# A change to a kernel

A Trainium2 kernel in raw Bass. Each change is traced through the code before it is run; then its result is given, and at the end why.

## The inputs

From the reference program:

~~~python
kernel_name = 'mk_gnn_resnorm_d4_gnn_r8_24d7ff'
~~~

The reference program's inputs, by name, type and shape:

~~~text
x: float32 [512, 512]
src: int32 [16384]
dst: int32 [16384]
edge_attr_4: float32 [16384, 4]
edge_attr_8: float32 [16384, 8]
L0_gnn_W: float32 [8, 64, 512]
L0_gnn_a: float32 [8, 128]
L1_gnn_Wq: float32 [512, 2048]
L1_gnn_bq: float32 [2048]
L1_gnn_Wk: float32 [512, 2048]
L1_gnn_bk: float32 [2048]
L1_gnn_Wv: float32 [512, 2048]
L1_gnn_bv: float32 [2048]
L1_gnn_Wskip: float32 [512, 2048]
L1_gnn_bskip: float32 [2048]
L1_gnn_Wlin: float32 [2048, 512]
L1_gnn_blin: float32 [512]
L1_gnn_gamma: float32 [512]
L1_gnn_beta: float32 [512]
L2_gnn_W_up0: float32 [128, 128]
L2_gnn_W_up1: float32 [128, 128]
L2_gnn_W_mlp1: float32 [8, 64]
L2_gnn_W_mlp2: float32 [64, 64]
L2_gnn_W_mlp3: float32 [64, 64]
L2_gnn_W_mlp4: float32 [64, 512]
L2_gnn_W_out0: float32 [256, 128]
L2_gnn_W_out1: float32 [256, 128]
L3_gnn_W1: float32 [512, 1024]
L3_gnn_att_src1: float32 [4, 256]
L3_gnn_att_dst1: float32 [4, 256]
L3_gnn_b1: float32 [1024]
L3_gnn_W2: float32 [1024, 1024]
L3_gnn_att_src2: float32 [4, 256]
L3_gnn_att_dst2: float32 [4, 256]
L3_gnn_b2: float32 [1024]
L3_gnn_fcW: float32 [1024, 512]
L3_gnn_fcb: float32 [512]
~~~

## The kernel

This version passes the check below. Parts that the changes do not touch are left out, as marked.

~~~python
from contextlib import ExitStack
import concourse.bass as bass
from concourse import mybir
F32 = mybir.dt.float32
F32R = mybir.dt.float32r
BF16 = mybir.dt.bfloat16
F16 = mybir.dt.float16
I32 = mybir.dt.int32
U32 = mybir.dt.uint32
ALU = mybir.AluOpType
ACT = mybir.ActivationFunctionType
AX = mybir.AxisListType
P = 128
N = 512
D = 512
E = 16384
NB = N // P
KB = D // P
ET = E // P
UNIT = 4 * P
NU = E // UNIT + NB - 1
REC = 16
NEG = -1.0e30
# ... lines 24 to 28 left out
MUL = 128
HID = 64
SILU_2MOM = 1.679177
SPLIT_PASSES = ((0, 0), (0, 1), (1, 0))
class Steps:
    def __init__(self, eng, sem, turn=0, per_turn=0):
        self.eng, self.sem, self.base, self.n, self.per_turn = eng, sem, turn * per_turn, 0, per_turn
    def link(self, instruction):
        self.mark(instruction)
        self.wait()
    def mark(self, instruction):
        instruction.then_inc(self.sem, 1)
        self.n += 1
    def wait(self):
        self.eng.wait_ge(self.sem, self.base + self.n)
    def done(self):
        assert self.n == self.per_turn, self.n
def graph_kernel(nc, x, src, dst, ea, ef, w0, a0, wq, bq, wk, bk, wv, bv, wskip, bskip, wlin, blin, gamma, beta,
# ... lines 47 to 49 left out
    with ctx:
        def sem(name):
            return ctx.enter_context(nc.semaphore(name))
        def sb(name, shape, dt=F32, where=ctx):
            return where.enter_context(nc.sbuf_tensor(name, shape, dt))
        ps = [ctx.enter_context(nc.psum_tensor(f"bank{b}", [P, 512], F32)) for b in range(8)]
        records = nc.dram_tensor("records", [(NU + 1) * UNIT, REC], F32)
        xup_dram = nc.dram_tensor("xup_dram", [N, 4 * MUL], F32)
        ident = sb("ident", [P, P])
        ones = sb("ones", [P, P])
        iota = sb("iota", [P, N])
# ... lines 61 to 69 left out
        s_stage = [sem(f"s_stage{b}") for b in range(2)]
        s_wh, s_split = sem("s_wh"), sem("s_split")
        s_b1 = sem("s_load_bias1")
        s_gate_dve, s_gate_pool, s_gate_sp = sem("s_gate_dve"), sem("s_gate_pool"), sem("s_gate_sp")
        def psum4(b):
            return ps[b][:, :].rearrange("p (c n) -> p c n", c=4)
        def layernorm(dve, s, s_var, s_std, src_t, dst_t):
            for c in range(NB):
                s.mark(dve.bn_stats(ln_stat[:, c, :], src_t[:, c, :]))
            s.wait()
            for c in range(NB):
                s.mark(dve.bn_aggr(ln_mv[:, c, :], ln_stat[:, c, :]))
            s.wait()
            dve.tensor_scalar(ln_std[:, :], ln_mv[:, :, 1], EPS, None, ALU.add).then_inc(s_var, 1)
# ... lines 84 to 88 left out
            s.wait()
# ... lines 90 to 93 left out
        wA, wB, wC = ([sb(f"w{n}{part}", [P, KB, D], F32R, lay1) for part in ("_hi", "_lo")] for n in "ABC")
# ... lines 95 to 108 left out
        def split_weights(pool, i, job):
            half, turn = job % 2, i * (3 - job % 2) + job // 2
            w = (wA, wB, wC, wA, wB)[job]
            pool.wait_ge(s_stage[half], turn * 16 + 16)
            pool.sem_inc(s_gate_pool, 1)
            pool.tensor_copy(w[0][:, :, :], stage[:, half, :, :]).then_inc(s_wh, 1)
            pool.wait_ge(s_wh, i * 5 + job + 1)
            pool.sem_inc(s_gate_pool, 1)
            pool.tensor_tensor(w[1][:, :, :], stage[:, half, :, :], w[0][:, :, :].bitcast(F32), ALU.subtract)\
                .then_inc(s_split, 1)
        with ExitStack() as c0:
# ... lines 120 to 160 left out
            s_idx, s_att, s_x, s_w0, s_a0, s_fill = (sem(n) for n in ("s_idx", "s_att", "s_x", "s_w0", "s_a0", "s_fill"))
            s_const, s_ident, s_iota, s_tot, s_off = (sem(n) for n in ("s_const", "s_ident", "s_iota", "s_tot", "s_off"))
            s_loc, s_pos, s_rec, s_cp = (sem(n) for n in ("s_loc", "s_pos", "s_rec", "s_cp"))
            s_sent = [sem(f"s_sent{b}") for b in range(2)]
            s_fillset, s_oh, s_ohfree, s_cnt, s_cs = (sem(n) for n in ("s_fillset", "s_oh", "s_ohfree", "s_cnt", "s_cs"))
            s_t0, s_t0c, s_xh, s_xhc, s_zero = (sem(n) for n in ("s_t0", "s_t0c", "s_xh", "s_xhc", "s_zero"))
            s_mT, s_mTc = sem("s_mT"), sem("s_mTc")
            s_v0, s_diag, s_sjb, s_ts, s_em, s_ex = (sem(n) for n in ("s_v0", "s_diag", "s_sjb", "s_ts", "s_em", "s_ex"))
            s_nm, s_xT, s_xTc, s_o, s_y, s_vl0 = (sem(n) for n in ("s_nm", "s_xT", "s_xTc", "s_o", "s_y", "s_vl0"))
            s_ln0, s_ln0r, s_lnx0, s_xT0, s_xT0c = (sem(n) for n in ("s_ln0", "s_ln0r", "s_lnx0", "s_xT0", "s_xT0c"))
            with nc.Block() as block:
# ... lines 172 to 195 left out
                def _(pool):
                    pool.iota(iota_i[:, :], pattern=[[1, N]], base=0, channel_multiplier=0).then_inc(s_iota, 1)
# ... lines 198 to 209 left out
                    pool.tensor_copy(rec[:, :, 12].bitcast(I32), src_i[:, :]).then_inc(s_rec, 1)
# ... lines 211 to 218 left out
                    def send(i, first):
                        for b in range(2):
                            if not first:
                                pool.wait_ge(s_sent[b], i * 64)
                            pool.tensor_copy(rbuf[:, b, :, :], rec[:, bass.ds(i * 8 + b * 4, 4), :]).then_inc(s_cp, 1)
                            pool.tensor_copy(ibuf[:, b, :], pos_i[:, bass.ds(i * 8 + b * 4, 4)]).then_inc(s_cp, 1)
                            pool.wait_ge(s_cp, i * 4 + b * 2 + 2)
                            pool.sem_inc(s_gate_pool, 1)
# ... lines 227 to 246 left out
                def _(pe):
# ... lines 248 to 272 left out
                    for c in range(NB):
                        pe.matmul(ps[4 + c][:, :], zero_b[:, 0:P], zero_b[:, :], start=True, stop=False,
                                  skip_group_check=True)
# ... lines 276 to 284 left out
                    for c in range(NB):
                        mm = pe.matmul(ps[4 + c][:, :], zero_b[:, 0:P], zero_b[:, :], start=False, stop=True,
                                       skip_group_check=True)
# ... lines 288 to 318 left out
                def _(act):
# ... lines 320 to 322 left out
                    for n in range(2 * KB):
                        act.wait_ge(s_t0, n + 1)
                        t = xT if n < KB else w0T
                        act.activation(t[:, n % KB, :], ps[n % 2][:, :], ACT.Copy).then_inc(s_t0c, 1)
                    for c in range(NB):
                        act.wait_ge(s_xh, c + 1)
                        act.activation(xh[:, c, :], ps[c % 2][:, :], ACT.Copy).then_inc(s_xhc, 1)
                    with act.Fori(0, H0) as h:
                        act.wait_ge(s_sjb, h + 1)
                        def tsum_step(c):
                            act.wait_ge(s_em, h * 4 + c + 1)
                            act.activation(tsum[:, c % 2, :], ps[0][:, :], ACT.Identity,
                                           bias=sij[:, 1, c, bass.ds(h, 1)]).then_inc(s_ts, 1)
# ... lines 336 to 339 left out
                        def evac_step(c):
                            act.wait_ge(s_xT, h * 4 + c + 1)
                            act.wait_ge(s_o, h * 4 + c + 1)
                            act.activation(exT[:, c % 2, :, :].rearrange("p g n -> p (g n)"), ps[2 + c % 2][:, :],
                                           ACT.Copy).then_inc(s_xTc, 1)
# ... lines 345 to 357 left out
                    for k in range(KB):
                        act.wait_ge(s_xT0, k + 1)
                        act.activation(xT[:, k, :], ps[k % 2][:, :], ACT.Copy).then_inc(s_xT0c, 1)
                @block.vector
                def _(dve):
# ... lines 363 to 378 left out
                    s.wait()
# ... lines 380 to 382 left out
                    s.wait()
# ... lines 384 to 395 left out
                    s.wait()
# ... lines 397 to 405 left out
                    with dve.Fori(0, ET // 4) as i:
                        for k in range(4):
# ... lines 408 to 410 left out
                            dve.tensor_scalar(ohs[:, k, :], iota_h[:, :], src_f[:, bass.ds(i * 4 + k, 1)], None,
                                              ALU.is_equal).then_inc(s_oh, 1)
                    dve.wait_ge(s_xhc, NB)
                    dve.wait_ge(s_a0, 32)
                    for c in range(NB):
                        for j in range(2):
                            s.mark(dve.tensor_tensor(prod[:, j, :], xh[:, c, :], a_b[:, j, :, :].rearrange("p h f -> p (h f)"), ALU.mult))
                        s.wait()
# ... lines 419 to 421 left out
                        s.wait()
# ... lines 423 to 425 left out
                    s.wait()
                    for c in range(NB):
                        ins = dve.tensor_scalar(nomask[:, c, :], count[:, c, :], 0.0, NEG, ALU.is_equal, ALU.mult)
                    ins.then_inc(s_cs, 1)
# ... lines 430 to 436 left out
                    with dve.Fori(0, H0) as h:
                        v = Steps(dve, s_vl0, h, 12)
                        dve.wait_ge(s_ts, h * 4 + 4)
                        dve.tensor_tensor(diag[:, :, :], ident[:, None, :].to_broadcast([P, NB, P]),
                                          sij[:, 0, :, bass.ds(h, 1)].to_broadcast([P, NB, P]), ALU.mult).then_inc(s_diag, 1)
                        def score(c):
                            dve.wait_ge(s_ts, h * 4 + c + 5)
                            dve.sem_inc(s_gate_dve, 1)
                            dve.tensor_tensor_reduce(esc[:, c % 2, :], tsum[:, c % 2, :], maskT[:, c, :], 1.0, -3.0e38,
                                                     ALU.mult, ALU.max, emx[:, c % 2:c % 2 + 1]).then_inc(s_em, 1)
# ... lines 447 to 452 left out
                            dve.tensor_scalar(nmx[:, c:c + 1], nmx[:, c:c + 1], -1.0, None, ALU.mult).then_inc(s_nm, 1)
                        def result(c):
# ... lines 455 to 457 left out
                            dve.scalar_tensor_tensor(y0[:, c, bass.ds(h * F0, F0)], ps[4 + c % 2][:, 0:F0],
                                                     rinv[:, c:c + 1], xs[:, c, bass.ds(h * F0, F0)],
                                                     ALU.mult, ALU.add).then_inc(s_y, 1)
# ... lines 461 to 472 left out
        with ExitStack() as c1:
# ... lines 474 to 491 left out
            s_bv, s_bTp, s_bT, s_xs1 = (sem(n) for n in ("s_bv", "s_bTp", "s_bT", "s_xs1"))
            s_full, s_free, s_hi, s_nm1, s_e1, s_c1, s_n1 = (sem(n) for n in ("s_full", "s_free", "s_hi", "s_nm1", "s_e1", "s_c1", "s_n1"))
            s_vt, s_vlo, s_xl, s_d1, s_h1v, s_xlast = (sem(n) for n in ("s_vt", "s_vlo", "s_xl", "s_d1", "s_h1v", "s_xlast"))
            s_ln1a, s_ln1ar, s_ln1b, s_ln1br = (sem(n) for n in ("s_ln1a", "s_ln1ar", "s_ln1b", "s_ln1br"))
# ... lines 496 to 498 left out
            with nc.Block() as block:
# ... lines 500 to 525 left out
                def _(pe):
# ... lines 527 to 536 left out
                    def product(bank, left, lcols, right, start=True, stop=True):
                        for k in range(KB):
                            for n, (a, b) in enumerate(SPLIT_PASSES):
                                mm = pe.matmul(bank, left[a][:, k, lcols], right[b][:, k, :],
                                               start=(start and k == 0 and n == 0),
                                               stop=(stop and k == KB - 1 and n == len(SPLIT_PASSES) - 1),
                                               skip_group_check=True)
# ... lines 544 to 584 left out
                    for c in range(NB):
                        for k in range(KB):
                            for part in range(2):
                                mm = pe.matmul(ps[c][:, k * P:(k + 1) * P], xa_s[part][:, k, c * P:(c + 1) * P], ident_r[:, :],
                                               start=False, stop=(k == KB - 1 and part == 1), skip_group_check=True)
                    mm.then_inc(s_xlast, 1)
                @block.scalar
                def _(act):
                    act.activation(xT_s[0][:, :, :], xT[:, :, :], ACT.Copy).then_inc(s_xs1, 1)
                    act.activation(ident_r[:, :], ident[:, :], ACT.Copy).then_inc(s_bT, 1)
                    act.wait_ge(s_bTp, 1)
                    act.activation(bT[:, :, :].rearrange("p a b -> p (a b)"), ps[4][:, 0:48], ACT.Copy).then_inc(s_bT, 1)
                    act.wait_ge(s_bT, 2)
                    with act.Fori(0, H1) as i:
                        h = act.snap((H1 - 1) - i)
                        for j, (t, base) in enumerate(((q_or_v, GQ), (k_or_p, GK))):
                            for c in range(KB):
                                act.wait_ge(s_full, i * GROUPS + base + c + 2)
                                act.activation(t[0][:, c, :], ps[4 + c][:, :], ACT.Identity,
                                               bias=bT[:, j, bass.ds(h * KB + c, 1)]).then_inc(s_hi, 1)
                        def scaled(c):
                            act.wait_ge(s_c1, i * 4 + c + 3)
                            act.activation(pn1[:, c, :], pc1[:, c % 2, :], ACT.Copy, scale=ri1[:, c:c + 1])\
                               .then_inc(s_n1, 1)
                        for c in range(NB):
                            act.wait_ge(s_nm1, i * 4 + c + 1)
                            act.wait_ge(s_c1, i * 4 + c + 1)
                            act.activation(pr1[:, c % 2, :], sm1[:, c % 2, :], ACT.Exp, bias=nm1[:, c:c + 1],
                                           scale=SCALE1).then_inc(s_e1, 1)
# ... lines 614 to 616 left out
                        for c in range(NB):
                            act.wait_ge(s_vt, i * 4 + c + 1)
                            act.activation(q_or_v[0][:, c, :], vt1[:, c % 2, :], ACT.Copy).then_inc(s_hi, 1)
                        for c in range(NB):
                            act.wait_ge(s_full, i * GROUPS + GT + c + 2)
                            act.activation(k_or_p[0][:, :, c * P:(c + 1) * P], psum4(4 + c), ACT.Copy).then_inc(s_hi, 1)
                        for c in range(KB):
                            act.wait_ge(s_full, i * GROUPS + GA + c + 2)
                            act.activation(xa_s[0][:, c, :], ps[4 + c][:, :], ACT.Identity,
                                           bias=bT[:, 2, bass.ds(h * KB + c, 1)]).then_inc(s_hi, 1)
# ... lines 627 to 629 left out
                def _(dve):
# ... lines 631 to 635 left out
                    dve.tensor_tensor(xT_s[1][:, :, :], xT[:, :, :], xT_s[0][:, :, :].bitcast(F32), ALU.subtract)\
                       .then_inc(s_xs1, 1)
                    dve.wait_ge(s_bT, 2)
                    with dve.Fori(0, H1) as i:
                        h = dve.snap((H1 - 1) - i)
                        v = Steps(dve, s_d1, i, 12)
                        def low(t, base, hi_base, bias):
                            for c in range(KB):
                                dve.wait_ge(s_hi, i * 20 + hi_base + c + 1)
                                dve.sem_inc(s_gate_dve, 1)
                                dve.scalar_tensor_tensor(t[1][:, c, :], ps[4 + c][:, :], bT[:, bias, bass.ds(h * KB + c, 1)],
                                                         t[0][:, c, :].bitcast(F32), ALU.add, ALU.subtract).then_inc(s_free, 1)
                        low(q_or_v, GQ, HQ, 0)
                        low(k_or_p, GK, HK, 1)
                        def score(c):
# ... lines 651 to 653 left out
                            dve.tensor_tensor_reduce(sm1[:, c % 2, :], ps[4 + c][:, :], nomask[:, c, :], 1.0, -3.0e38,
                                                     ALU.add, ALU.max, mx1[:, c:c + 1]).then_inc(s_free, 1)
                            dve.wait_ge(s_free, i * GROUPS + GS + c + 5)
                            dve.tensor_scalar(nm1[:, c:c + 1], mx1[:, c:c + 1], -SCALE1, None, ALU.mult).then_inc(s_nm1, 1)
                        def weigh(c):
# ... lines 659 to 661 left out
                            v.link(dve.tensor_tensor_reduce(pc1[:, c % 2, :], pr1[:, c % 2, :], count[:, c, :], 1.0, 0.0,
                                                            ALU.mult, ALU.add, dn1[:, c:c + 1]))
                            v.link(dve.tensor_scalar(dn1[:, c:c + 1], dn1[:, c:c + 1], 1.0e-30, None, ALU.max))
                            v.link(dve.reciprocal(ri1[:, c:c + 1], dn1[:, c:c + 1]))
# ... lines 666 to 674 left out
                        v.done()
                        dve.wait_ge(s_bv, 16)
                        def v_low(c):
                            dve.wait_ge(s_hi, i * 20 + HV + c + 1)
                            dve.tensor_tensor(q_or_v[1][:, c, :], vt1[:, c % 2, :], q_or_v[0][:, c, :].bitcast(F32),
                                              ALU.subtract).then_inc(s_vlo, 1)
                        for c in range(NB):
# ... lines 682 to 686 left out
                            dve.tensor_tensor(vt1[:, c % 2, :], ps[4 + c][:, :], bvb[:, bass.ds(h, 1), :].rearrange("p a c -> p (a c)"),
                                              ALU.add).then_inc(s_vt, 1)
# ... lines 689 to 692 left out
                        for c in range(NB):
                            dve.wait_ge(s_hi, i * 20 + HT + c + 1)
                            dve.tensor_tensor(k_or_p[1][:, :, c * P:(c + 1) * P], psum4(4 + c),
                                              k_or_p[0][:, :, c * P:(c + 1) * P].bitcast(F32), ALU.subtract).then_inc(s_free, 1)
                        low(xa_s, GA, HA, 2)
                    s = Steps(dve, s_h1v)
                    dve.wait_ge(s_xlast, 1)
                    for c in range(NB):
                        s.mark(dve.tensor_copy(h1[:, c, :], ps[c][:, :]))
                    s.wait()
                    layernorm(dve, s, s_ln1a, s_ln1ar, h1, h1)
                    for c in range(NB):
                        s.mark(dve.tensor_tensor(h1[:, c, :], h1[:, c, :], gamma_b[:, :], ALU.mult))
                    s.wait()
                    for c in range(NB):
                        s.mark(dve.tensor_tensor(h1[:, c, :], h1[:, c, :], beta_b[:, :], ALU.add))
                    s.wait()
                    for c in range(NB):
                        s.mark(dve.tensor_tensor(h1[:, c, :], h1[:, c, :], xs[:, c, :], ALU.add))
                    s.wait()
                    layernorm(dve, s, s_ln1b, s_ln1br, h1, xs)
        lay1.close()
        lay3 = ExitStack()
        w31_sb = sb("w31_sb", [P, KB, W3], F32, lay3)
        w32_sb = sb("w32_sb", [P, W3 // P, W3], F32, lay3)
        fcw_sb = sb("fcw_sb", [P, W3 // P, D], F32, lay3)
        fcb_b = sb("fcb_b", [P, D], F32, lay3)
        b3row = sb("b3row", [W3 // P, 2, P], F32, lay3)
        s_w3 = [sem(f"s_w3_{n}") for n in range(3)]
        s_b3 = sem("s_b3")
        with ExitStack() as c2:
            def t2(name, shape, dt=F32):
                return sb(name, shape, dt, c2)
# ... lines 726 to 733 stand in the diff
            rb = t2("rb", [P, 2, 4, REC])
            sg = t2("sg", [P, 2, 4, 4 * MUL])
# ... lines 736 to 752 stand in the diff
            assert NU == 2 * LOOPS + 1
            with nc.Block() as block:
                @block.sync
                def _(sp):
                    sp.dma_start(wup[:, 0, :], wup0).then_inc(s_w2, 16)
# ... lines 758 to 765 stand in the diff
                        sp.wait_ge(s_msg, u * 4 + 4)
                        sp.sem_inc(s_gate_sp, 1)
                        sp.dma_start(rb[:, b, :, :], records.ap()[bass.ds(u * UNIT, UNIT), :].rearrange("(p t) k -> p t k", p=P))\
                            .then_inc(s_rl[b], 16)
                    load(0, 0)
                    load(1, 1)
                    sp.wait_ge(s_upc, NB)
                    sp.dma_start(xup_dram.ap().rearrange("(c p) d -> p c d", p=P), xup[:, :, :]).then_inc(s_xup, 16)
                    sp.dma_start(w31_sb[:, :, :], w31.rearrange("(k p) c -> p k c", p=P)).then_inc(s_w3[0], 16)
                    sp.dma_start(w32_sb[:, :, :], w32.rearrange("(k p) c -> p k c", p=P)).then_inc(s_w3[1], 16)
                    sp.dma_start(fcw_sb[:, :, :], fcw.rearrange("(k p) c -> p k c", p=P)).then_inc(s_w3[2], 16)
                    sp.dma_start(fcb_b[:, :], fcb.partition_broadcast(P)).then_inc(s_b3, 16)
                    sp.dma_start(b3row[:, 0, :], b31.rearrange("(c p) -> c p", p=P)).then_inc(s_b3, 16)
                    sp.dma_start(b3row[:, 1, :], b32.rearrange("(c p) -> c p", p=P)).then_inc(s_b3, 16)
                    with sp.Fori(0, LOOPS) as j:
                        load(j * 2 + 2, 0)
# ... lines 782 to 804 stand in the diff
                        for c in range(NB):
                            part = xs[:, c, 0:MUL] if m == 0 else xs[:, c, MUL + m - 1:D:3]
                            mm = pe.transpose(ps[m % 2][:, c * P:(c + 1) * P], part, ident[:, :])
                        mm.then_inc(s_uT, 1)
                    pe.wait_ge(s_uTc, 4)
                    for c in range(NB):
                        if c >= 2:
                            pe.wait_ge(s_upc, c - 1)
                        for m in range(4):
                            mm = pe.matmul(ps[2 + c % 2][:, m * MUL:(m + 1) * MUL], uT[:, m, c * P:(c + 1) * P],
                                           wup[:, min(m, 1), :], start=True, stop=True)
                        mm.then_inc(s_up, 1)
                    pe.wait_ge(s_upc, NB)
                    def edge_mlp(u, turn, b, step):
                        if step == 0:
                            pe.wait_ge(s_rl[b], turn * 16 + 16)
# ... lines 821 to 857 stand in the diff
                    weights(0, 0, 0)
# ... lines 859 to 870 stand in the diff
                            pe.wait_ge(s_mT2c, m - 1)
                        for g in range(NB):
                            col = (g * 8 + m) * MUL
                            mm = pe.transpose(ps[4 + m % 2][:, g * P:(g + 1) * P], acc[:, col:col + MUL], ident[:, :])
                        mm.then_inc(s_mT2, 1)
                    pe.wait_ge(s_mT2c, 8)
                    for c in range(NB):
                        if c >= 2:
                            pe.wait_ge(s_o2c, c - 1)
                        for m in range(4):
                            a, b = (0, 1) if m == 0 else (1 + m, 4 + m)
                            for half, blk in enumerate((a, b)):
                                mm = pe.matmul(ps[c % 2][:, m * MUL:(m + 1) * MUL], mT[:, blk, c * P:(c + 1) * P],
                                               wout[:, min(m, 1), half, :], start=(half == 0), stop=(half == 1))
                        mm.then_inc(s_o2, 1)
                @block.scalar
                def _(act):
# ... lines 888 to 911 stand in the diff
                    root(act, s_ln2, s_ln2r)
# ... lines 913 to 945 stand in the diff
                        for half in range(2):
# ... lines 947 to 964 stand in the diff
                        sc2 = 1.0 / (16.0 * 10.0)
                        s.mark(dve.scalar_tensor_tensor(y2[:, c, 0:MUL], ps[c % 2][:, 0:MUL], sc2, xs[:, c, 0:MUL], ALU.mult, ALU.add))
                        dve.scalar_tensor_tensor(y2[:, c, MUL:].rearrange("p (v m) -> p m v", m=3),
                                                 ps[c % 2][:, MUL:].rearrange("p (m v) -> p m v", m=3), sc2,
                                                 xs[:, c, MUL:].rearrange("p (v m) -> p m v", m=3),
                                                 ALU.mult, ALU.add).then_inc(s_o2c, 1)
                    s.wait()
                    dve.wait_ge(s_o2c, NB)
                    layernorm(dve, s, s_ln2, s_ln2r, y2, xs)
        with ExitStack() as c3:
            def t3_(name, shape, dt=F32):
                return sb(name, shape, dt, c3)
            K3 = W3 // P
            FB = F3 // P
            att_b = t3_("att_b", [P, 2, 2, H3, F3])
            b3T = t3_("b3T", [P, 2, K3])
            hs3 = t3_("hs3", [P, NB, W3])
            o3T = [t3_("o3T0", [P, K3, N]), w31_sb[:, :, :].rearrange("p k (a n) -> p (k a) n", n=N)]
            sd3 = t3_("sd3", [P, 2, NB, H3])
            diag3 = t3_("diag3", [P, NB, P])
            ts3, l3, lm3, e3, pc3 = (t3_(n, [P, 2, N]) for n in ("ts3", "l3", "lm3", "e3", "pc3"))
            pn3 = t3_("pn3", [P, NB, N])
            junk3 = pn3[:, :, :].rearrange("p c (a f) -> p (c a) f", f=F3)
            pT3 = t3_("pT3", [P, NB, N])
            mx3, nm3, dn3, ri3 = (t3_(n, [P, 4]) for n in ("mx3", "nm3", "dn3", "ri3"))
            hcur = t3_("hcur", [P, NB, F3])
            y3 = hs3[:, :, 0:D]
            s_att3, s_b3p, s_b3T, s_loops, s_y3, s_out = (sem(n) for n in ("s_att3", "s_b3p", "s_b3T", "s_loops", "s_y3", "s_out"))
            s_ln3, s_ln3r, s_x3, s_x3c, s_v3 = (sem(n) for n in ("s_ln3", "s_ln3r", "s_x3", "s_x3c", "s_v3"))
            q = {n: sem(f"s3_{n}") for n in ("hp", "hc", "dg", "bc", "t", "l", "e", "nm", "c", "n", "p", "pc", "g", "oc",
                                             "cur", "v", "vl")}
            NH = 2 * NB
            def conv_tensor(pe, j, w_sb, kc, in_T):
                for c in range(NB):
                    for half in range(2):
                        n = 2 * c + half
                        if n >= 2 or j:
                            pe.wait_ge(q["hc"], j * NH + n - 1)
                        for k in range(kc):
                            mm = pe.matmul(ps[n % 2][:, :], in_T[:, k, c * P:(c + 1) * P],
                                           w_sb[:, k, half * 512:(half + 1) * 512], start=(k == 0), stop=(k == kc - 1))
                        mm.then_inc(q["hp"], 1)
                with pe.Fori(j * H3, (j + 1) * H3) as t:
# ... lines 1008 to 1026 left out
            def conv_scalar(act, j, out_T):
                for n in range(2 * NB):
                    act.wait_ge(q["hp"], j * NH + n + 1)
                    act.activation(hs3[:, n // 2, (n % 2) * 512:(n % 2 + 1) * 512], ps[n % 2][:, :], ACT.Copy)\
                        .then_inc(q["hc"], 1)
                with act.Fori(j * H3, (j + 1) * H3) as t:
                    h = t - j * H3
                    act.wait_ge(q["bc"], t + 1)
                    def plus(c):
                        act.wait_ge(q["l"], t * 4 + c + 1)
                        act.activation(ts3[:, c % 2, :], ps[2][:, :], ACT.Identity, bias=sd3[:, 1, c, bass.ds(h, 1)])\
# ... lines 1038 to 1042 left out
                    def transposed(c):
                        act.wait_ge(q["p"], t * 4 + c + 5)
                        act.wait_ge(q["g"], t * 2 + 2)
                        act.activation(pT3[:, :, c * P:(c + 1) * P], psum4(4 + c % 2), ACT.Copy).then_inc(q["pc"], 1)
# ... lines 1047 to 1058 left out
                    for f in range(FB):
                        act.wait_ge(q["g"], t * 2 + f + 3)
                        act.activation(out_T[:, bass.ds(h * FB + f, 1), :].rearrange("p a n -> p (a n)"), ps[6 + f][:, :],
                                       ACT.Relu, bias=b3T[:, j, bass.ds(h * FB + f, 1)]).then_inc(q["oc"], 1)
            def conv_pool(pool, j):
                pool.wait_ge(q["hc"], (j + 1) * NH)
                with pool.Fori(j * H3, (j + 1) * H3) as t:
                    h = t - j * H3
                    pool.wait_ge(q["g"], t * 2 + 2)
                    pool.sem_inc(s_gate_pool, 1)
                    pool.tensor_copy(hcur[:, :, :], hs3[:, :, bass.ds(h * F3, F3)]).then_inc(q["cur"], 1)
                    for c in range(NB):
                        pool.wait_ge(q["c"], t * 4 + c + 3)
                        pool.wait_ge(q["p"], t * 4 + c + 1)
                        pool.sem_inc(s_gate_pool, 1)
                        pool.tensor_scalar(pn3[:, c, :], pc3[:, c % 2, :], ri3[:, c:c + 1], 1.0, ALU.mult, ALU.mult)\
                            .then_inc(q["n"], 1)
            def conv_vector(dve, j):
                s = Steps(dve, q["v"], j, NB * 2 * H3)
                for c in range(NB):
                    dve.wait_ge(q["hc"], j * NH + 2 * c + 2)
                    for h in range(H3):
                        for e in range(2):
                            s.mark(dve.tensor_tensor_reduce(junk3[:, 2 * h + e, :], hs3[:, c, h * F3:(h + 1) * F3],
                                                            att_b[:, j, e, h, :], 1.0, 0.0, ALU.mult, ALU.add,
                                                            sd3[:, e, c, h:h + 1]))
                    s.wait()
                with dve.Fori(j * H3, (j + 1) * H3) as t:
                    h = t - j * H3
                    v = Steps(dve, q["vl"], t, 16)
                    dve.wait_ge(q["t"], t * 4 + 4)
                    dve.tensor_tensor(diag3[:, :, :], ident[:, None, :].to_broadcast([P, NB, P]),
                                      sd3[:, 0, :, bass.ds(h, 1)].to_broadcast([P, NB, P]), ALU.mult).then_inc(q["dg"], 1)
                    def score(c):
                        dve.wait_ge(q["t"], t * 4 + c + 5)
                        dve.scalar_tensor_tensor(l3[:, c % 2, :], ts3[:, c % 2, :], 0.2, ts3[:, c % 2, :],
                                                 ALU.mult, ALU.max).then_inc(q["l"], 1)
# ... lines 1096 to 1098 left out
                        v.link(dve.tensor_tensor_reduce(lm3[:, c % 2, :], l3[:, c % 2, :], nomask[:, c, :], 1.0, -3.0e38,
                                                        ALU.add, ALU.max, mx3[:, c:c + 1]))
                        dve.tensor_scalar(nm3[:, c:c + 1], mx3[:, c:c + 1], -1.0, None, ALU.mult).then_inc(q["nm"], 1)
# ... lines 1102 to 1119 left out
            with nc.Block() as block:
# ... lines 1121 to 1159 left out
                def _(act):
                    for k in range(KB):
                        act.wait_ge(s_loops, k + 1)
                        act.activation(xT[:, k, :], ps[k % 2][:, :], ACT.Copy).then_inc(s_x3, 1)
                    act.wait_ge(s_b3p, 1)
                    act.activation(b3T[:, :, :].rearrange("p a b -> p (a b)"), ps[3][:, 0:2 * K3], ACT.Copy).then_inc(s_b3T, 1)
# ... lines 1166 to 1174 left out
                def _(dve):
# ... lines 1176 to 1179 left out
                    s.wait()
                    for c in range(NB):
                        s.mark(dve.tensor_scalar(nomask[:, c, :], count[:, c, :], 0.0, NEG, ALU.is_equal, ALU.mult))
                    s.wait()
# ... lines 1184 to 1193 left out
                    s.wait()
                    for c in range(NB):
                        s.mark(dve.tensor_tensor(y3[:, c, :], y3[:, c, :], xs[:, c, :], ALU.add))
                    s.wait()
# ... lines 1198 to 1222 left out
~~~

## The check

Each version is built for the chip and then run in the instruction-level simulator with its race detector on. The run must end, and the outputs must be finite and agree with the reference within bounds. A version can fail by a data race, a semaphore race, a deadlock, NaN or inf, wrong values, a read of memory that it has not written, or a refusal by the build. The simulator fills memory that was never written with NaN and refuses most reads of bytes that still belong to an earlier tile.

## Change 1, to the kernel above

~~~diff
--- before.py
+++ after.py
@@ -726,8 +726,9 @@
             wup = t2("wup", [P, 2, MUL])
             wmA = t2("wmA", [8, HID])
             wmB = t2("wmB", [HID, HID])
-            wmC = t2("wmC", [HID, HID])
-            wm4_sb = t2("wm4_sb", [HID, 4 * MUL])
+            wmC = t2("wmC", [HID, 2, HID])
+            wm4_sb = t2("wm4_sb", [P, 4 * MUL])
+            wm4_s = [t2(f"wm4{part}", [P, 4 * MUL], F32R) for part in ("_hi", "_lo")]
             wout = t2("wout", [P, 2, 2, MUL])
             uT = t2("uT", [P, 4, N])
             xup = t2("xup", [P, NB, 4 * MUL])
@@ -736,17 +737,23 @@
             efT = t2("efT", [8, UNIT])
             hA = t2("hA", [HID, UNIT])
             hB = t2("hB", [HID, UNIT])
-            h3 = t2("h3", [HID, 2, UNIT])
+            hC = t2("hC", [P, UNIT])
+            h3 = t2("h3", [P, 2, UNIT], F32R)
             oh = t2("oh", [P, 2, P])
-            msg = t2("msg", [P, 2, 8, MUL])
-            dot = t2("dot", [P, 2, 3, MUL])
+            oh_r = t2("oh_r", [P, 2, P], F32R)
+            msg = t2("msg", [P, 2, 5, MUL])
+            p3f = t2("p3f", [P, 2, 3, MUL])
+            p3_s = [t2(f"p3{part}", [P, 2, 3, MUL], F32R) for part in ("_hi", "_lo")]
+            part4 = t2("part4", [P, 2, 3, MUL])
+            dot = t2("dot", [P, 2, 2, MUL])
             acc = t2("acc", [P, NB * 8 * MUL])
-            mT = t2("mT", [P, 8, N])
-            y2 = t2("y2", [P, NB, D])
+            mT = sg[:, :, :, :].rearrange("p b k d -> p (b k) d")
+            y2 = uT
             s_w2, s_uT, s_uTc, s_up, s_upc, s_xup = (sem(n) for n in ("s_w2", "s_uT", "s_uTc", "s_up", "s_upc", "s_xup"))
             s_rl = [sem(f"s_rl{b}") for b in range(2)]
-            s_sg = [sem(f"s_sg{b}") for b in range(2)]
-            s_m, s_mc, s_w, s_msg, s_sc, s_fl, s_d2, s_d2v = (sem(n) for n in ("s_m", "s_mc", "s_w", "s_msg", "s_sc", "s_fl", "s_d2", "s_d2v"))
+            s_sg = [[sem(f"s_sg{b}{k}") for k in range(4)] for b in range(2)]
+            s_h3, s_part4, s_dot, s_dotp, s_p3, s_p3h, s_p3l = (sem(n) for n in ("s_h3", "s_part4", "s_dot", "s_dotp", "s_p3", "s_p3h", "s_p3l"))
+            s_m, s_mc, s_w, s_msg, s_sc, s_fl, s_d2 = (sem(n) for n in ("s_m", "s_mc", "s_w", "s_msg", "s_sc", "s_fl", "s_d2"))
             s_mT2, s_mT2c, s_o2, s_o2c = (sem(n) for n in ("s_mT2", "s_mT2c", "s_o2", "s_o2c"))
             s_ln2, s_ln2r, s_w4, s_gate_pe = (sem(n) for n in ("s_ln2", "s_ln2r", "s_w4", "s_gate_pe"))
             LOOPS = (NU - 1) // 2
@@ -758,8 +765,9 @@
                     sp.dma_start(wup[:, 1, :], wup1).then_inc(s_w2, 16)
                     sp.dma_start(wmA[:, :], wm1).then_inc(s_w2, 16)
                     sp.dma_start(wmB[:, :], wm2).then_inc(s_w2, 16)
-                    sp.dma_start(wmC[:, :], wm3).then_inc(s_w2, 16)
-                    sp.dma_start(wm4_sb[:, :], wm4).then_inc(s_w2, 16)
+                    for half in range(2):
+                        sp.dma_start(wmC[:, half, :], wm3).then_inc(s_w2, 16)
+                        sp.dma_start(wm4_sb[half * HID:(half + 1) * HID, :], wm4).then_inc(s_w2, 16)
                     for j, w in enumerate((wout0, wout1)):
                         sp.dma_start(wout[:, j, :, :], w.rearrange("(k p) v -> p k v", p=P)).then_inc(s_w2, 16)
                     def load(u, b):
@@ -782,23 +790,51 @@
                         load(j * 2 + 3, 1)
                 @block.gpsimd
                 def _(pool):
-                    def gather(u, turn, b):
-                        pool.wait_ge(s_rl[b], turn * 16 + 16)
-                        pool.sem_inc(s_gate_pool, 1)
+                    def gather(turn, b, k):
+                        if k == 0:
+                            pool.wait_ge(s_rl[b], turn * 16 + 16)
+                            pool.sem_inc(s_gate_pool, 1)
+                        pool.indirect_dma_start(sg[:, b, k, :], None, xup_dram.ap()[:, :],
+                                                bass.IndirectOffsetOnAxis(ap=rb[:, b, k, 12:13].bitcast(I32), axis=0))\
+                            .then_inc(s_sg[b][k], 16)
+                    def dots(u, k):
+                        p, d = part4[:, k % 2, :, :], dot[:, k % 2, :, :]
+                        pool.wait_ge(s_part4, u * 4 + k + 1)
+                        pool.wait_ge(s_msg, u * 4 + k + 7)
+                        pool.tensor_tensor(d[:, 0, :], p[:, 0, :], p[:, 1, :], ALU.add).then_inc(s_dotp, 1)
+                        pool.wait_ge(s_dotp, u * 4 + k + 1)
+                        pool.tensor_tensor(d[:, 1, :], d[:, 0, :], p[:, 2, :], ALU.add).then_inc(s_dot, 1)
+                    def low_h3(u, b):
+                        pool.wait_ge(s_mc, u * 5 + 5)
+                        pool.tensor_tensor(h3[HID:P, b, :], hC[HID:P, :], h3[HID:P, b, :].bitcast(F32), ALU.subtract)\
+                            .then_inc(s_h3, 1)
+                    def unit(u, next_turn, b, more):
                         for k in range(4):
-                            pool.indirect_dma_start(sg[:, b, k, :], None, xup_dram.ap()[:, :],
-                                                    bass.IndirectOffsetOnAxis(ap=rb[:, b, k, 12:13].bitcast(I32), axis=0))\
-                                .then_inc(s_sg[b], 16)
+                            dots(u, k)
+                            pool.wait_ge(s_dot, u * 4 + k + 3)
+                            if k == 2:
+                                low_h3(u + 1, 1 - b)
+                                pool.wait_ge(s_h3, u + 3)
+                            pool.sem_inc(s_gate_pool, 1)
+                            if more:
+                                gather(next_turn, 1 - b, k)
+                    low_h3(0, 0)
+                    pool.wait_ge(s_h3, 2)
                     pool.wait_ge(s_xup, 16)
-                    gather(0, 0, 0)
-                    with pool.Fori(0, LOOPS) as j:
-                        gather(j * 2 + 1, j, 1)
-                        gather(j * 2 + 2, j + 1, 0)
-                    pool.wait_ge(s_sg[0], 64 * (LOOPS + 1))
-                    pool.wait_ge(s_sg[1], 64 * LOOPS)
+                    for k in range(4):
+                        gather(0, 0, k)
+                    unit(0, 0, 0, True)
+                    with pool.Fori(0, LOOPS - 1) as j:
+                        unit(j * 2 + 1, j + 1, 1, True)
+                        unit(j * 2 + 2, j + 1, 0, True)
+                    unit(NU - 2, LOOPS, 1, True)
+                    unit(NU - 1, 0, 0, False)
+                    for k in range(4):
+                        pool.wait_ge(s_sg[0][k], 16 * (LOOPS + 1))
+                        pool.wait_ge(s_sg[1][k], 16 * LOOPS)
                 @block.tensor
                 def _(pe):
-                    pe.wait_ge(s_w2, 16 * 8)
+                    pe.wait_ge(s_w2, 16 * 10)
                     for m in range(4):
                         if m >= 2:
                             pe.wait_ge(s_uTc, m - 1)
@@ -821,37 +857,49 @@
                             for k in range(4):
                                 mm = pe.transpose(ps[6][0:8, k * P:(k + 1) * P], rb[:, b, k, 0:8], ident[:, :])
                         else:
-                            pe.wait_ge(s_mc, u * 4 + step)
+                            pe.wait_ge(s_mc, u * 5 + step)
                             pe.sem_inc(s_gate_pe, 1)
-                            w, t = ((wmA, efT), (wmB, hA), (wmC, hB))[step - 1]
-                            mm = pe.matmul(ps[6 + step % 2][0:HID, :], w[:, :], t[:, :], start=True, stop=True)
+                            w, t = ((wmA[:, :], efT), (wmB[:, :], hA), (wmC[:, :, :].rearrange("p a c -> p (a c)"), hB))[step - 1]
+                            mm = pe.matmul(ps[6 + step % 2][0:w.shape[1], :], w, t[:, :], start=True, stop=True)
                         mm.then_inc(s_m, 1)
                     def weights(u, b, k):
                         if k == 0:
-                            pe.wait_ge(s_mc, u * 4 + 4)
+                            pe.wait_ge(s_h3, u + 2)
                         pe.wait_ge(s_msg, u * 4 + k + 7)
-                        pe.matmul(ps[4 + k % 2][:, :], h3[:, b, k * P:(k + 1) * P], wm4_sb[:, :],
-                                  start=True, stop=True).then_inc(s_w, 1)
+                        for part in range(2):
+                            mm = pe.matmul(ps[4 + k % 2][:, :], h3[:, b, k * P:(k + 1) * P], wm4_s[part][:, :],
+                                           start=(part == 0), stop=(part == 1))
+                        mm.then_inc(s_w, 1)
                     def scatter(u, b, k):
                         if k == 0:
                             pe.wait_ge(s_fl, u + 1)
                         pe.wait_ge(s_msg, u * 4 + k + 9)
-                        for half in range(2):
-                            mm = pe.matmul(ps[2 * b + half][:, :], oh[:, k % 2, :],
-                                           msg[:, k % 2, 4 * half:4 * half + 4, :].rearrange("p a v -> p (a v)"),
-                                           start=(k == 0), stop=(k == 3))
+                        pe.matmul(ps[2 * b][:, :], oh[:, k % 2, :], msg[:, k % 2, 0:4, :].rearrange("p a v -> p (a v)"),
+                                  start=(k == 0), stop=(k == 3))
+                        pe.matmul(ps[2 * b + 1][:, 0:MUL], oh[:, k % 2, :], msg[:, k % 2, 4, :],
+                                  start=(k == 0), stop=(k == 3), skip_group_check=True)
+                    def scatter_p3(u, b, k):
+                        pe.wait_ge(s_p3l, u * 4 + k + 1)
+                        for part in range(2):
+                            mm = pe.matmul(ps[2 * b + 1][:, MUL:], oh_r[:, k % 2, :],
+                                           p3_s[part][:, k % 2, :, :].rearrange("p a v -> p (a v)"),
+                                           start=False, stop=(k == 3 and part == 1), skip_group_check=True)
                         mm.then_inc(s_sc, 1)
                     def unit(u, next_turn, b):
                         edge_mlp(u + 1, next_turn, 1 - b, 0)
                         weights(u, b, 1)
+                        edge_mlp(u + 1, next_turn, 1 - b, 1)
                         scatter(u, b, 0)
-                        edge_mlp(u + 1, next_turn, 1 - b, 1)
+                        scatter_p3(u, b, 0)
+                        edge_mlp(u + 1, next_turn, 1 - b, 2)
                         weights(u, b, 2)
-                        edge_mlp(u + 1, next_turn, 1 - b, 2)
                         scatter(u, b, 1)
+                        scatter_p3(u, b, 1)
                         edge_mlp(u + 1, next_turn, 1 - b, 3)
                         weights(u, b, 3)
                         scatter(u, b, 2)
+                        scatter_p3(u, b, 2)
+                        scatter(u, b, 3)
                     pe.wait_ge(s_w4, 1)
                     for step in range(4):
                         edge_mlp(0, 0, 0, step)
@@ -859,12 +907,12 @@
                     unit(0, 0, 0)
                     with pe.Fori(0, LOOPS) as j:
                         weights(j * 2 + 1, 1, 0)
-                        scatter(j * 2, 0, 3)
+                        scatter_p3(j * 2, 0, 3)
                         unit(j * 2 + 1, j + 1, 1)
                         weights(j * 2 + 2, 0, 0)
-                        scatter(j * 2 + 1, 1, 3)
+                        scatter_p3(j * 2 + 1, 1, 3)
                         unit(j * 2 + 2, j + 1, 0)
-                    scatter(NU - 1, 0, 3)
+                    scatter_p3(NU - 1, 0, 3)
                     pe.wait_ge(s_fl, NU + 2)
                     for m in range(8):
                         if m >= 2:
@@ -888,24 +936,61 @@
                     act.sem_inc(s_msg, 8)
                     act.sem_inc(s_sc, 2)
                     act.sem_inc(s_fl, 2)
+                    act.sem_inc(s_h3, 1)
+                    act.sem_inc(s_dot, 2)
                     for m in range(4):
                         act.wait_ge(s_uT, m + 1)
                         act.activation(uT[:, m, :], ps[m % 2][:, :], ACT.Copy).then_inc(s_uTc, 1)
                     for c in range(NB):
                         act.wait_ge(s_up, c + 1)
                         act.activation(xup[:, c, :], ps[2 + c % 2][:, :], ACT.Copy, scale=MUL ** -0.5).then_inc(s_upc, 1)
-                    def edge_mlp(u, b):
-                        act.wait_ge(s_m, u * 4 + 1)
-                        act.activation(efT[:, :], ps[6][0:8, :], ACT.Copy).then_inc(s_mc, 1)
-                        for step, t, scale in ((1, hA[:, :], 8 ** -0.5), (2, hB[:, :], SILU_2MOM * HID ** -0.5),
-                                               (3, h3[:, b, :], SILU_2MOM * HID ** -0.5)):
-                            act.wait_ge(s_m, u * 4 + step + 1)
-                            act.activation(t, ps[6 + step % 2][0:HID, :], ACT.Silu, scale=scale).then_inc(s_mc, 1)
-                    edge_mlp(0, 0)
-                    edge_mlp(1, 1)
-                    with act.Fori(0, LOOPS) as j:
-                        edge_mlp(j * 2 + 2, 0)
-                        edge_mlp(j * 2 + 3, 1)
+                    def edge_mlp(u, b, step):
+                        act.wait_ge(s_m, u * 4 + step + 1)
+                        src_ps = ps[6 + step % 2]
+                        if step == 0:
+                            act.activation(efT[:, :], src_ps[0:8, :], ACT.Copy).then_inc(s_mc, 1)
+                        elif step < 3:
+                            act.activation((hA, hB)[step - 1][:, :], src_ps[0:HID, :], ACT.Silu,
+                                           scale=(8 ** -0.5, SILU_2MOM * HID ** -0.5)[step - 1]).then_inc(s_mc, 1)
+                        else:
+                            act.wait_ge(s_h3, u + 1)
+                            act.activation(hC[:, :], src_ps[:, :], ACT.Silu, scale=SILU_2MOM * HID ** -0.5).then_inc(s_mc, 1)
+                            act.wait_ge(s_mc, u * 5 + 4)
+                            act.activation(h3[:, b, :], hC[:, :], ACT.Copy).then_inc(s_mc, 1)
+                    def products(u, turn, b, k):
+                        act.wait_ge(s_rl[b], turn * 16 + 16)
+                        act.wait_ge(s_sg[b][k], turn * 16 + 16)
+                        act.wait_ge(s_dot, u * 4 + k + 1)
+                        for m in range(3):
+                            ins = act.activation(part4[:, k % 2, m, :], sg[:, b, k, (1 + m) * MUL:(2 + m) * MUL], ACT.Copy,
+                                                 scale=rb[:, b, k, 9 + m:10 + m])
+                        ins.then_inc(s_part4, 1)
+                    def high(u, k):
+                        act.wait_ge(s_p3, u * 4 + k + 1)
+                        act.activation(p3_s[0][:, k % 2, :, :], p3f[:, k % 2, :, :], ACT.Copy).then_inc(s_p3h, 1)
+                    def unit(u, turn, next_turn, b, more):
+                        edge_mlp(u + 1, 1 - b, 0)
+                        products(u, turn, b, 1)
+                        high(u, 0)
+                        edge_mlp(u + 1, 1 - b, 1)
+                        products(u, turn, b, 2)
+                        high(u, 1)
+                        edge_mlp(u + 1, 1 - b, 2)
+                        products(u, turn, b, 3)
+                        high(u, 2)
+                        edge_mlp(u + 1, 1 - b, 3)
+                        if more:
+                            products(u + 1, next_turn, 1 - b, 0)
+                        high(u, 3)
+                    for step in range(4):
+                        edge_mlp(0, 0, step)
+                    products(0, 0, 0, 0)
+                    unit(0, 0, 0, 0, True)
+                    with act.Fori(0, LOOPS - 1) as j:
+                        unit(j * 2 + 1, j, j + 1, 1, True)
+                        unit(j * 2 + 2, j + 1, j + 1, 0, True)
+                    unit(NU - 2, LOOPS - 1, LOOPS, 1, True)
+                    unit(NU - 1, LOOPS, 0, 0, False)
                     for m in range(8):
                         act.wait_ge(s_mT2, m + 1)
                         act.activation(mT[:, m, :], ps[4 + m % 2][:, :], ACT.Copy).then_inc(s_mT2c, 1)
@@ -913,33 +998,35 @@
                 @block.vector
                 def _(dve):
                     s = Steps(dve, s_d2)
-                    dve.wait_ge(s_w2, 16 * 8)
+                    dve.wait_ge(s_w2, 16 * 10)
                     c4 = SILU_2MOM * HID ** -0.5
-                    dve.tensor_scalar(wm4_sb[:, 0:3 * MUL], wm4_sb[:, 0:3 * MUL], c4, None, ALU.mult)
-                    dve.tensor_scalar(wm4_sb[:, 3 * MUL:], wm4_sb[:, 3 * MUL:], c4 * 3.0 ** -0.5, None, ALU.mult).then_inc(s_w4, 1)
+                    s.mark(dve.tensor_scalar(wm4_sb[:, 0:3 * MUL], wm4_sb[:, 0:3 * MUL], c4, None, ALU.mult))
+                    s.link(dve.tensor_scalar(wm4_sb[:, 3 * MUL:], wm4_sb[:, 3 * MUL:], c4 * 3.0 ** -0.5, None, ALU.mult))
+                    s.link(dve.tensor_copy(wm4_s[0][:, :], wm4_sb[:, :]))
+                    dve.tensor_tensor(wm4_s[1][:, :], wm4_sb[:, :], wm4_s[0][:, :].bitcast(F32), ALU.subtract).then_inc(s_w4, 1)
                     s.link(dve.memset(acc[:, :], 0.0))
-                    def messages(v, u, turn, b, k):
+                    def messages(u, turn, b, k):
                         y = [rb[:, b, k, 8 + m:9 + m] for m in range(4)]
                         feat, w, out_ = sg[:, b, k, :], ps[4 + k % 2], msg[:, k % 2, :, :]
                         if k == 0:
                             dve.wait_ge(s_rl[b], turn * 16 + 16)
-                            dve.wait_ge(s_sg[b], turn * 64 + 64)
-                        d = dot[:, k % 2, :, :]
-                        dve.wait_ge(s_msg, u * 4 + k + 7)
-                        v.link(dve.tensor_scalar(d[:, 0, :], feat[:, MUL:2 * MUL], y[1], None, ALU.mult))
-                        v.link(dve.scalar_tensor_tensor(d[:, 1, :], feat[:, 2 * MUL:3 * MUL], y[2], d[:, 0, :], ALU.mult, ALU.add))
-                        v.mark(dve.scalar_tensor_tensor(d[:, 2, :], feat[:, 3 * MUL:4 * MUL], y[3], d[:, 1, :], ALU.mult, ALU.add))
+                        dve.wait_ge(s_sg[b][k], turn * 16 + 16)
                         dve.wait_ge(s_sc, u * 4 + k + 1)
-                        dve.tensor_scalar(oh[:, k % 2, :], iota[:, 0:P], rb[:, b, k, 13:14], None, ALU.is_equal)
                         dve.wait_ge(s_w, u * 4 + k + 1)
+                        dve.scalar_tensor_tensor(p3f[:, k % 2, :, :], w[:, None, 2 * MUL:3 * MUL].to_broadcast([P, 3, MUL]),
+                                                 y[0], feat[:, MUL:].rearrange("p (m v) -> p m v", m=3),
+                                                 ALU.mult, ALU.mult).then_inc(s_p3, 1)
+                        for t in (oh, oh_r):
+                            dve.tensor_scalar(t[:, k % 2, :], iota[:, 0:P], rb[:, b, k, 13:14], None, ALU.is_equal)
                         dve.scalar_tensor_tensor(out_[:, 0, :], w[:, 0:MUL], y[0], feat[:, 0:MUL], ALU.mult, ALU.mult)
                         for m in range(3):
                             dve.scalar_tensor_tensor(out_[:, 2 + m, :], w[:, MUL:2 * MUL], y[1 + m], feat[:, 0:MUL],
                                                      ALU.mult, ALU.mult)
-                        dve.scalar_tensor_tensor(out_[:, 5:8, :], w[:, None, 2 * MUL:3 * MUL].to_broadcast([P, 3, MUL]), y[0],
-                                                 feat[:, MUL:].rearrange("p (m v) -> p m v", m=3), ALU.mult, ALU.mult)
-                        v.wait()
-                        dve.tensor_tensor(out_[:, 1, :], w[:, 3 * MUL:4 * MUL], d[:, 2, :], ALU.mult).then_inc(s_msg, 1)
+                        dve.wait_ge(s_dot, u * 4 + k + 3)
+                        dve.tensor_tensor(out_[:, 1, :], w[:, 3 * MUL:4 * MUL], dot[:, k % 2, 1, :], ALU.mult).then_inc(s_msg, 1)
+                        dve.wait_ge(s_p3h, u * 4 + k + 1)
+                        dve.tensor_tensor(p3_s[1][:, k % 2, :, :], p3f[:, k % 2, :, :], p3_s[0][:, k % 2, :, :].bitcast(F32),
+                                          ALU.subtract).then_inc(s_p3l, 1)
                     def flush(u, b):
                         base = dve.value_load(ubase[0:1, bass.ds(u, 1)], min_val=0, max_val=(NB - 1) * 8 * MUL)
                         dve.wait_ge(s_sc, u * 4 + 4 + 2)
@@ -947,18 +1034,14 @@
                             t = acc[:, bass.ds(base + half * 512, 512)]
                             ins = dve.tensor_tensor(t, ps[2 * b + half][:, :], t, ALU.add)
                         ins.then_inc(s_fl, 1)
-                    v = Steps(dve, s_d2v)
                     for k in range(4):
-                        messages(v, 0, 0, 0, k)
+                        messages(0, 0, 0, k)
                     with dve.Fori(0, LOOPS) as j:
-                        v = Steps(dve, s_d2v, j + 1 - 1, 24)
-                        v.base = v.base + 12
                         for b, u, turn in ((1, j * 2 + 1, j), (0, j * 2 + 2, j + 1)):
                             for k in range(4):
-                                messages(v, u, turn, b, k)
+                                messages(u, turn, b, k)
                                 if k == 0:
                                     flush(u - 1, 1 - b)
-                        v.done()
                     flush(NU - 1, 0)
                     for c in range(NB):
                         dve.wait_ge(s_o2, c + 1)
~~~

### Trace

1. The diff, hunk by hunk.
- Tensors: `wmC` becomes [HID, 2, HID]. `wm4_sb` takes 128 partitions and gains the F32R pair `wm4_s`. New are `hC`, `oh_r`, `p3f`, `p3_s`, `part4`. `h3` becomes [P, 2, UNIT] F32R; `msg` drops to 5 blocks and `dot` to 2. `mT` is now a view of `sg`, and `y2` is `uT`.
- Semaphores: `s_sg` becomes 2x4; seven names are added; `s_d2v` goes.
- SP: `wm3` and `wm4` are loaded twice.
- Pool: it gathers per k, adds partial dots (`dots`), and forms the low half of `h3` (`low_h3`).
- PE: `s_mc` stride is 5, `weights` has two passes, scatter is split into `scatter` and `scatter_p3`, and the order in `unit` changes.
- ACT: a per-step MLP, `products`, `high`, and two more preset semaphores.
- DVE: weight split, new `messages`, no `Steps` v.

2. Space, bytes per partition. Gone: `mT` 16384, `y2` 8192, `msg` 3072, `dot` 1024, in all 28672. Added: `wmC` 256, `wm4_s` 4096, `hC` 2048, `oh_r` 1024, `p3f` 3072, `p3_s` 6144, `part4` 3072, in all 19712. The scope shrinks by 8960. Semaphores grow by 12; the printed ones come to about 145 against the 256 on the core, of which some are reserved. The left-out declarations are not countable.

3. Does `s_w2` reach 160? The DMAs are wup 2, wmA and wmB 2, the half loop 4, wout 2: ten, so 160. Both waiters use `16 * 10`.

4. MLP. ACT increments `s_mc` five times per unit: efT, hA, hB, hC, h3. PE step s waits `u * 5 + step`. Unit 1 step 1 waits 6, so unit 0's read of bank 7 (count 4) is over. Step 0 rewrites bank 6 after step 3 has already waited for `u*5+3`, the last bank 6 read. Step 3's `w` is [64, 128], its output ps[7][0:128, :], within one bank.

5. `hC` and `h3`. `s_h3` starts at 1, and `low_h3(u)` raises it to u+2. ACT waits u+1 before rewriting `hC`, which means `low_h3(u-1)` has read it. Pool waits `u * 5 + 5`, the h3 copy. PE waits u+2. Rewriting h3[b] for u against `weights(u-2)`: ACT waits `s_m` for step 3 of u, issued behind those matmuls, and the TensorE page says matmuls complete in program order. The product is [hi; lo] against [w_hi; w_hi] plus [w_lo; w_lo], which sums to the full product. Both operands are F32R, written as F32R by ACT, Pool or DVE. `wm4_s` is linked write by write and released by `s_w4`.

6. Dots, with i = 4u+k. `s_dot` starts at 2; `dots(i)` brings it to i+3. ACT `products(i)` waits i+1, so `dots(i-2)` has read `part4[k % 2]`. Pool waits `s_part4` i+1 and `s_msg` i+7, so `messages(i-2)` has read `dot[k % 2]`. The Pool read of `d[:, 0, :]` follows the `s_dotp` wait. DVE waits i+3 before the read. Could the preset 2 be confused with Pool's increments? Pool's first `dots` waits on `s_part4`, which ACT raises only after its presets.

7. `sg` and `rb`. The gather for (u+1, k) overwrites what unit u-1 used at index i-4, and `dots(u, k)` has waited for `messages(i-2)`. Turns: unit 0 gathers unit 1 at turn 0; unit 2j+1 gathers 2j+2 at turn j+1; unit 33 gathers 34 at turn 17. NU = 35 and LOOPS = 17, so final counts are 18*16 and 17*16, matching the tail waits. The `rb` reload waits `s_msg` at 4u+4, which is `messages(u-2, 3)`; that message waited on `s_dot`, hence on `products`, the new ACT reader of `rb`.

8. High and low p3. DVE writes `p3f` after `s_sc` i+1 (`scatter_p3(i-2)` complete). ACT writes `p3_s[0]` after `s_p3`, so both PE and DVE have left that slot. DVE reads `p3f` and `p3_s[0]` after `s_p3h`, which also covers its own earlier write. PE reads after `s_p3l`. `msg` and `oh` slots are released by the same `s_sc`, since `scatter(i-2)` precedes `scatter_p3(i-2)` on PE.

9. Does the bank split damage accumulation? Bank 2b+1 gets `start=(k == 0)` on columns 0:128 and `start=False` on 128:512. The PSUM page says the starting matmul clears bits over the whole bank of the written quadrants, with all 128 partitions written here. In each unit `scatter(u,b,0)` comes before `scatter_p3(u,b,0)`, so the latter overwrites stale data; later k add. No second start falls inside the unit. Blocks 0..3, 4, 5..7 fill the 1024 columns in the order `acc` expects.

10. Flush. `flush(u)` waits 4u+6, which is 2 plus 4(u+1) calls of `scatter_p3`. Removing `v.link` might leave `acc` written by `flush(u-1)` unobserved by `flush(u)`. The PE's `scatter_p3(u,3)` waited for an `s_p3l` issued by DVE after `flush(u-1)`, so the chain through `s_sc` orders it. Banks of u+1 wait `s_fl` u+2, that is `flush(u-1)`.

11. Cycles, unit 0. Pool after dots 2 needs `s_mc` 10: ACT edge(1,3). ACT needs products 3 (dots 1) and high 2 (message 2's `p3f`), which needs scatter_p3 0 and weights 2. PE reaches weights 2 after `s_mc` 7, which ACT gives after high 0. PE edge(1,3) follows scatter_p3 1, which needs message 1 and high 1, both before ACT edge(1,2). Dots 3 then follows `low_h3(1)`, message 3 follows, and PE `scatter(0,0,3)` proceeds. PE `weights(1,1,0)` needs `s_h3` 3, already given. High 3 waits behind products 4, whose gather was issued by Pool at k = 0. The cycle does not close.

12. Middle and last trips. Unit 1's edge(2,0) needs load(2), released at `s_msg` 12, message 3; high 3 and the final scatter precede it on their engines. At unit 34, Pool calls `low_h3(35, 1)`, ACT runs edge_mlp(35, 1), PE runs it with `s_rl[1]` at 288, and SP's last load is unit 35 into `rb[1]`: 18 loads. `records` has NU+1 units. `more` False drops products and gathers on both sides.

13. Aliases. ACT writes `mT` (`sg`) after `s_mT2`, behind PE's `s_fl` NU+2, hence after every DVE read; gathers had all been awaited by `products`. DVE writes `y2` (`uT`) after `s_o2`, long past the PE reads. Each is fully written before its readers.

14. Operands. GpSimd touches only SBUF. `activation` Copy with an AP scale occurs in the passing code as `scale=ri1`. DVE ops have at most one PSUM tensor. The purpose of the gate semaphores is not stated; the new DMA issues and PE steps keep theirs.

15. Nothing fails in the traced lines. The riskiest new access is the `start=False` write to columns 128:512 of bank 2b+1, closed by `scatter(u, b, 0)` with `start=(k == 0)` issued just before `scatter_p3(u, b, 0)`. The forecast is a pass; the remaining doubt lies in the long four-engine wait cycle and in left-out declarations.

Verdict before the run: it passes the check (chance of passing: 84 in 100).

### Result

The version failed with a data race.

~~~text
RaceCondition: Serialization hazard (Pool instruction with Q7 core 4 reading SBUF partitions 64-79 then Pool instruction with Q7 core 0 reading SBUF partitions 64-79): the earlier instruction completes at semaphore $191 >= 16 and engine Pool has only waited for $191 >= 0 when the current instruction issues; two Q7 cores both reading, or both writing, the same 16 SBUF partitions at the same time can corrupt data and hang the Pool engine (seen on trn2 hardware). Make the Pool engine wait for the earlier instruction's completion before it issues the current one.
Earlier instruction:
I-2317 :  PL DMACopy out=[dt.float32@sg_set+2048:[[4096, 128], [1, 512]]] in=[dt.float32@xup_dram_set:[[512, 512], [1, 512]], dt.int32@rb_set+76:[[128, 128], [1, 1]], R[Pool_last_index_2315]] queue=qPoolDynamic mode=Copy oob_is_err=True cce_op=AluOpType.bypass single_packet=False ant_dge_precooked=False  update:S[s_sg10]+=16
Current instruction:
I-2335 :  PL TensorTensor wait:S[s_mc]>=10 out=[dt.float32r@h3_set+66048:[[1024, 64], [1, 512]]] in=[dt.float32@hC_set+32768:[[512, 64], [1, 512]], dt.float32@h3_set+66048:[[1024, 64], [1, 512]]] op=AluOpType.subtract  update:S[s_h3]++1
~~~

## Trying a fix

I-2317 is the gather for `sg[:, 1, 0, :]`: its index read of `rb` gives core 4 partitions 64-79 and completes at `s_sg10` 16. I-2335 is `low_h3(1, 1)`. Its operands start at `HID` = 64, and Q7 cores are counted from an operand's start partition, so core 0 reads 64-79. In `unit(0, 0, 0, True)` the gathers for k = 0 and 1 are issued before `low_h3` at k = 2, and Pool has waited on neither. The new slice `HID:P` set this off. Matching cores or a wait for both gathers would repair it. Moving the low half to `0:HID` gives matching cores without a wait: ACT writes the high values to both halves, and both halves of `wm4_sb` hold `wm4`, so swapping the halves leaves the product the same. No other printed Pool compute starts above partition 0.

~~~diff
--- before.py
+++ after.py
@@ -807,5 +807,5 @@
                     def low_h3(u, b):
                         pool.wait_ge(s_mc, u * 5 + 5)
-                        pool.tensor_tensor(h3[HID:P, b, :], hC[HID:P, :], h3[HID:P, b, :].bitcast(F32), ALU.subtract)\
+                        pool.tensor_tensor(h3[0:HID, b, :], hC[0:HID, :], h3[0:HID, b, :].bitcast(F32), ALU.subtract)\
                             .then_inc(s_h3, 1)
                     def unit(u, next_turn, b, more):
~~~

With the start at partition 0, core k touches partitions 16k to 16k+15 in both the gather and the subtract, so no group is shared by two cores. No semaphore count, size or allocation changes. PE still contracts all 128 rows after `s_h3`, and the sum of low and high products is unchanged apart from rounding order. The remaining risk is a fault later in the four-engine pipeline that this early stop hid. Chance of passing: 85 in 100.

The patched version passed the check.

The run confirms that moving the subtraction to `0:HID` clears the message and that the outputs stay within bounds; the patched version was not run on a chip. It cures the fault: cores 0 to 3 each serve their own 16 partitions, and cores 4 to 7 have no share of the subtraction. No wait was added, no overlap or part of the change is given up, and the printed lines show no second place to mend.

## Why change 1 failed

The deciding rule comes from the message: two Q7 cores must not both read, or both write, the same 16 SBUF partitions unless Pool has waited for the earlier instruction. Before the change, the Pool block of this scope held gathers and no compute instruction, and ACT wrote the last MLP layer, so no Pool operand there started above partition 0.

The hazard is real on trn2. Whether this pair overlaps on a chip is unclear (not run): Pool had waited for `dots(0, 2)`, which needs all eight cores, and the Trainium skill's TensorE page calls each Q7 strict FIFO. That orders the pair only if a core's index read for the gather ends before the core takes its next instruction, which the printed code does not show.

The trace in hindsight. Step 5 followed `low_h3` only through `s_mc` and `s_h3`, and step 14 closed Pool with "GpSimd touches only SBUF". Neither asked which Q7 core serves `hC[HID:P, :]`; the operand was treated like any full-height one, as if program order on Pool were enough. The printed code showed the difference: `low_h3` is the one added Pool compute instruction whose operands start at 64, while those of `dots` start at 0. The waits around it, `s_dot, u * 4 + k + 3` before and `s_h3, u + 3` after, cover Pool's `dots` and the order towards later gathers, but not the completion of the two gathers issued just before it in the same unit. Step 7 checked gathers for their data only. Recounted, the totals of steps 2, 3, 7, 11 and 12 hold, and the patched version keeps them; step 15's "Nothing fails in the traced lines", its forecast of a pass and its choice of riskiest access do not hold.

To carry over. When Pool instructions on shared partitions start at different partitions, whichever comes first, map the Q7 cores of each from its own start. Where two different cores would both read, or both write, the same 16 partitions, either make the cores match, as here, or let Pool wait for the earlier instruction's completion, gathers included. A read and a write of the same bytes through different cores need their ordinary wait as well.
